# A change to a kernel

A Trainium2 kernel in raw Bass. Each change is traced through the code before it is run; then its result is given, and at the end why.

## The inputs

From the reference program:

~~~python
kernel_name = 'mk_vit_tower_d1_tok_img768_r4_37714f'
~~~

The reference program's inputs, by name, type and shape:

~~~text
x: float32 [64, 3, 112, 112]
L0_tok_ln1_g: float32 [3840]
L0_tok_ln1_b: float32 [3840]
L0_tok_w1: float32 [3840, 192]
L0_tok_b1: float32 [192]
L0_tok_ln2_g: float32 [960]
L0_tok_ln2_b: float32 [960]
L0_tok_w2: float32 [960, 192]
L0_tok_b2: float32 [192]
L0_attn_ln_g: float32 [192]
L0_attn_ln_b: float32 [192]
L0_attn_qw: float32 [192, 192]
L0_attn_qb: float32 [192]
L0_attn_kw: float32 [192, 192]
L0_attn_kb: float32 [192]
L0_attn_vw: float32 [192, 192]
L0_attn_vb: float32 [192]
L0_attn_inw: float32 [576, 192]
L0_attn_inb: float32 [576]
L0_attn_mow: float32 [192, 192]
L0_attn_mob: float32 [192]
L0_attn_ow: float32 [192, 192]
L0_attn_ob: float32 [192]
L0_ffn_norm1_w: float32 [192]
L0_ffn_norm1_b: float32 [192]
L0_ffn_qkv_w: float32 [576, 192]
L0_ffn_qkv_b: float32 [576]
L0_ffn_proj_w: float32 [192, 192]
L0_ffn_proj_b: float32 [192]
L0_ffn_norm2_w: float32 [192]
L0_ffn_norm2_b: float32 [192]
L0_ffn_w_gate: float32 [192, 8]
L0_ffn_W1: float32 [8, 192, 768]
L0_ffn_b1: float32 [8, 768]
L0_ffn_W2: float32 [8, 768, 192]
L0_ffn_b2: float32 [8, 192]
~~~

## The kernel

This version passes the check below. Parts that the changes do not touch are left out, as marked.

~~~python
from contextlib import ExitStack
import concourse.bass as bass
from concourse import mybir
F32 = mybir.dt.float32
BF16 = mybir.dt.bfloat16
I32 = mybir.dt.int32
U32 = mybir.dt.uint32
ALU = mybir.AluOpType
ACT = mybir.ActivationFunctionType
X = mybir.AxisListType.X
P = 128
B = 64
G = 7
T = G * G
D = 192
H2 = D // 2
EPS = 1e-5
CELL = 16
NC = 8
CH = 3
KC = CELL * CELL * CH // P
PATCH = 5 * CELL * CELL * CH
WAVE = PATCH // 4
NA = 7 * B
NB = 6 * B
WH = 6
WHD = D // WH
NWT = 11
POS = 66
FRONT = 0
STAT = 34
AH = 12
AHD = D // AH
NP = B // 2
E = 8
HID = 768
HC = HID // P
LOW = D - P
W1C = HID + HID // 2
ROWS = 128
NT = (2 * B * T + E * (ROWS - 1)) // ROWS
R = B * T + ROWS
DX = D + 1
NROW = E * R + ROWS
FAR = 1 << 20
TT = (T + 1) // 2
UNIT_AT = [(1, 2, 16), (2, 1, 16), (3, 0, 32)]
C_ID = 0
C_MK = C_ID + P
C_INV = C_MK + 10
C_SIX = C_INV + 4
C_KM = C_SIX + 2
C_NH = C_KM + 6
C_EPS = C_NH + 2
C_EI = C_EPS + 2
C_VAL = C_EI + E
C_ER = C_VAL + 2
C_J = C_ER + E
C_L8 = C_J + NT
C_TRI = C_L8 + E * E
C_ROW = C_TRI + P
C_SW = C_ROW + 2 * NP
C_SC = C_SW + 6 * STAT
NCONST = C_SC + 2
def run_slots(eng, n, depth, slot, unroll=2):
    def at(t, k, u, full):
        def item(lag):
            if not full and not 0 <= t - lag < n:
                return None
            return (t - lag, (u - lag) % unroll, k + (u - lag) // unroll)
        return item
    first = -(-(depth - 1) // unroll)
    last = n // unroll
# ... lines 74 to 80 left out
class Windows:
    def __init__(self, nc, ctx, sb, sem, A, const, ones, xnT, wqkv, colg, mowT, owT, hall, base_d, h2_d, pe1, pt1, pp, s):
        self.A = A
        self.nc, self.const, self.xnT, self.wqkv, self.colg, self.mowT, self.owT = nc, const, xnT, wqkv, colg, mowT, owT
        self.hall, self.base_d, self.h2_d, self.pe1, self.pt1, self.pp, self.s = hall, base_d, h2_d, pe1, pt1, pp, s
# ... lines 86 to 105 left out
    def gpsimd(self, pool):
        nc, xnT, stg = self.nc, self.xnT, self.stg
        pool.wait_ge(self.s["xh_out"], 24)
        def stage(i, u):
            if not (isinstance(i, int) and i < 2):
                pool.wait_ge(self.stg_used, i - 1)
            for h in range(2):
                src = xnT[:, h, bass.ds(FRONT + 6 * i, 6), :].rearrange("p (w s) b -> p s w b", s=3)
                last = nc.gpsimd.tensor_copy(stg[0:H2, u, h].rearrange("p s (w b) -> p s w b", w=2), src)
            last.then_inc(self.stg_set, 1)
        stage(1, 1)
        pool.wait_ge(self.pooled, 1)
        def add_up(i):
            pool.wait_ge(self.o_T, i)
            pool.wait_ge(self.w_pv, i + 1)
            nc.gpsimd.tensor_tensor(self.ob[:], self.pv[:, :, 0], self.pv[:, :, 1], ALU.add)
            pool.drain()
            nc.gpsimd.tensor_tensor(self.ob[:], self.ob[:], self.pv[:, :, 2], ALU.add).then_inc(self.w_o, 1)
# ... lines 124 to 131 left out
        def mix(item):
            i, u, _ = item(0)
            if u % 2 == 0:
                pool.wait_ge(self.mix_mm, i + 1)
                pool.wait_ge(self.acc_set, i + 1)
                nc.gpsimd.tensor_copy(self.st3[0:H2, u], self.accT[:, :, bass.ds(2 * i, 2), :].rearrange("p h t b -> p h (t b)")).then_inc(self.st3_set[0], 1)
        run_slots(pool, TT, 1, mix, 4)
    def tensor(self, pe):
        nc, mm = self.nc, self.nc.tensor.matmul
        pe1, pt1, pp, stg = self.pe1, self.pt1, self.pp, self.stg
        ident = self.const[:, C_ID:C_ID + P]
        pe.wait_ge(self.ones_row, 1)
        pe.wait_ge(self.stg0_set, 1)
        def qkv(i, u, s):
            if isinstance(i, int) and i == 0 and s < 2:
                pe.wait_ge(self.s["tok_free"], 26 + 2 * s)
            else:
                pe.wait_ge(self.qkv_out, 3 * i + s - 1)
            b = 2 * ((u + s) % 2)
            for n in range(2):
                mm(pe1[:, b + n, 0:288], stg[0:H2, u, 0, s], self.wqkv[0:H2, 0, n * 288:(n + 1) * 288], start=True, stop=False)
                last = mm(pe1[:, b + n, 0:288], stg[:, u, 1, s], self.wqkv[:, 1, n * 288:(n + 1) * 288], start=False, stop=True)
            last.then_inc(self.qkv_mm, 1)
            if s == 2:
                pe.drain().then_inc(self.stg_used, 1)
        def slot(item):
# ... lines 158 to 174 left out
            if c:
                i, u, _ = c
                pe.wait_ge(self.s["ow_ld"], 48)
                pe.wait_ge(self.o_out, i + 1)
                pe.wait_ge(self.so_out, i)
# ... lines 180 to 185 left out
        def mix(item):
            i, u, h = item(0)
            pe.wait_ge(self.st3_set[u % 2], 2 * h + u // 2 + 1)
            pe.wait_ge(self.h2_set, i + 1)
            mm(pe1[:, u, 0:D], self.st3[0:H2, u, 0], self.owT[0:H2, 0], start=True, stop=False)
            mm(pe1[:, u, 0:D], self.st3[:, u, 1], self.owT[:, 1], start=False, stop=True).then_inc(self.mix_mm, 1)
        run_slots(pe, TT, 1, mix, 4)
    def scalar(self, act):
        nc = self.nc
        pe1, pt1, pp, gall, colg = self.pe1, self.pt1, self.pp, self.gall, self.colg
        def gelus(parts):
            act.drain()
            for a, b in parts:
                part = gall[:, :, a:b].rearrange("p h t b -> p h (t b)")
                nc.scalar.activation(part, part, ACT.Gelu).then_inc(self.gelu_set, 1)
        act.wait_ge(self.s["tok_mm"], 25)
        for h in range(2):
            src = self.xnT[:, h, FRONT:FRONT + 6, :].rearrange("p (w s) b -> p s w b", s=3)
            last = nc.scalar.activation(self.stg[0:H2, 0, h].rearrange("p s (w b) -> p s w b", w=2), src, ACT.Copy)
        last.then_inc(self.stg0_set, 1)
        def qkv(i, u, s):
            if s == 0 and not (isinstance(i, int) and i < 2):
                act.wait_ge(self.qkv_free, i - 1)
            act.wait_ge(self.qkv_mm, 3 * i + s + 1)
            b = 2 * ((u + s) % 2)
            nc.scalar.activation(self.qkv[:, u, s].rearrange("p (n f) -> p n f", n=2), pe1[:, b:b + 2, 0:288], ACT.Copy).then_inc(self.qkv_out, 1)
        def slot(item):
            a, b, c = item(0), item(1), item(2)
            if a:
                qkv(*a[:2], 0)
            if a:
                qkv(*a[:2], 1)
            if b:
                i, u, _ = b
                act.wait_ge(self.w_sc, i + 1)
                nc.scalar.activation(self.ex[:], self.sc[:], ACT.Exp, scale=WHD ** -0.5).then_inc(self.w_ex, 1)
            if c:
                i, u, _ = c
                act.wait_ge(self.o_T, i + 1)
                nc.scalar.activation(self.oT[:], pt1[0:H2, :, 0:3 * P], ACT.Copy).then_inc(self.o_out, 1)
                if not a and not b:
                    gelus(((0, 16), (16, 32), (32, 48)))
            if a:
                qkv(*a[:2], 2)
            if c:
                i, u, _ = c
                act.wait_ge(self.so_mm, i + 1)
                for m in range(2):
                    dst = gall[:, m, bass.ds(6 * i, 6), :].rearrange("p (w s) b -> p s w b", s=3)
                    last = nc.scalar.activation(dst, pp[0:H2, m, 0:3 * P].rearrange("p (s w b) -> p s w b", s=3, w=2),
                                                ACT.Identity, bias=colg[:, m, 2:3])
                last.then_inc(self.so_out, 1)
        run_slots(act, NWT, 3, slot)
        gelus(((48, 66),))
        def mix(item):
            i, u, _ = item(0)
            if u % 2 == 1:
                act.wait_ge(self.mix_mm, i + 1)
                act.wait_ge(self.acc_set, i + 1)
                nc.scalar.activation(self.st3[0:H2, u], self.accT[:, :, bass.ds(2 * i, 2), :].rearrange("p h t b -> p h (t b)"), ACT.Copy).then_inc(self.st3_set[1], 1)
        run_slots(act, TT, 1, mix, 4)
    def set_ones_row(self, dve):
        self.nc.vector.memset(self.stg[H2:H2 + 1, :, 1].rearrange("p u s n -> p u (s n)"), 1.0).then_inc(self.ones_row, 1)
# ... lines 249 to 313 left out
        def mix(item):
            i, u, _ = item(0)
            dve.wait_ge(self.mix_mm, i + 5)
            row = self.hall[:, bass.ds(i, 1), :].rearrange("p o d -> p (o d)")
            v.tensor_tensor(row, row, self.pe1[:, u, 0:D], ALU.add).then_inc(self.h2_set, 1)
# ... lines 319 to 322 left out
        for dst, src in ((self.mowT[:], self.A["mowT"]), (self.owT[0:H2], self.A["owT"]), (self.owT[H2:H2 + 1, 1, :], self.A["ob"])):
# ... lines 324 to 335 left out
class Heads:
    def __init__(self, nc, ctx, sb, sem, A, const, ones, colg, x2, kbd, hall, h2_d, xs_d, yy_d, out, pe1, pt1, pp, s):
        self.nc, self.A, self.const, self.ones, self.colg, self.x2, self.kbd, self.hall = nc, A, const, ones, colg, x2, kbd, hall
        self.h2_d, self.xs_d, self.yy_d, self.out = h2_d, xs_d, yy_d, out
        self.pe1, self.pt1, self.pp, self.s = pe1, pt1, pp, s
# ... lines 341 to 369 left out
        self.idx = sb("idx", [P, 2], to=own)
# ... lines 371 to 375 left out
        self.dst = sb("dst", [P, 2, 2], I32, to=own)
# ... lines 377 to 406 left out
    def zero_tails(self, eng, experts):
        for e in experts:
            at = eng.value_load(self.meta[0:1, 2, e:e + 1], min_val=0, max_val=E * R - ROWS)
            eng.dma_start(self.xs_d[bass.ds(at, ROWS)], self.zero[:]).then_inc(self.zero_st, 16)
# ... lines 411 to 476 left out
        nc, v, st, const, hall, x2 = self.nc, self.nc.vector, self.st, self.const, self.hall, self.x2
        pe1, pp = self.pe1, self.pp
# ... lines 479 to 497 left out
        def row(t, i):
            return t[:, bass.ds(i, 1), :].rearrange("p o d -> p (o d)")
# ... lines 500 to 657 left out
        nc, f, pe1, pt1, pp, colg = self.nc, self.nc.scalar.activation, self.pe1, self.pt1, self.pp, self.colg
# ... lines 659 to 702 left out
        def expert(item):
            if not (b := item(1)):
                return
            i, u, h = b
            act.wait_ge(self.e_T, i + 3)
            f(self.xsT[:], pt1[:, u, 0:2 * ROWS].rearrange("p (h n) -> p h n", h=2), ACT.Copy).then_inc(self.e_xT, 1)
        def hidden(item):
            if not (b := item(2)):
                return
            i, u, h = b
            act.wait_ge(self.e_wc, i + 1)
            act.wait_ge(self.y_free, i + 1)
            act.wait_ge(self.e_h, i + 1)
            for c in range(HC):
                last = f(self.hT[:, u, c], pe1[:, 2 * u + c % 2, (c // 2) * ROWS:(c // 2 + 1) * ROWS], ACT.Gelu, bias=self.b1[:, u, c:c + 1])
                if c % 3 == 2:
                    last.then_inc(self.e_g, 1)
        def both(item):
            hidden(item)
            expert(item)
# ... lines 723 to 730 left out
        nc, mm, T_, pe1, pt1, pp = self.nc, self.nc.tensor.matmul, self.nc.tensor.transpose, self.pe1, self.pt1, self.pp
        ident, const = self.const[:, C_ID:C_ID + P], self.const
# ... lines 733 to 812 left out
                def chunk(n):
                    return pe1[:, 2 * u + n % 2, (n // 2) * ROWS:(n // 2 + 1) * ROWS]
# ... lines 815 to 835 left out
    def load_weights(self, sp):
        A = self.A
        for dst, src in ((self.wqk[0:H2], A["qkvT"]), (self.wqk[H2:H2 + 1, 1], A["qkvb"]), (self.wproj[0:H2], A["projT"]),
                         (self.wproj[H2:H2 + 1, 1], A["projb"]), (self.wgate[:], A["wgate"]), (self.n2[:, 0], A["n2"][0:1].to_broadcast([P, D])),
                         (self.n2[:, 1], A["n2"][1:2].to_broadcast([P, D]))):
            sp.dma_start(dst, src).then_inc(self.hw_ld, 16)
    def sync(self, sp):
        A, hall = self.A, self.hall
        sp.wait_ge(self.s["h2_st"], 160)
        starts = (0, NP // 16, NP // 4, NP // 2, NP)
        for g in range(4):
# ... lines 847 to 854 left out
        for dst, src in ((self.w1s[:], A["W1"].rearrange("e p f -> p e f")), (self.w2s[:], A["W2"].rearrange("e p c d -> p e (c d)")),
                         (self.b1s[:], A["b1"].rearrange("e p c -> p e c")),
                         (self.b2s[:].rearrange("p e d -> p (e d)"), A["b2"].rearrange("e d -> (e d)").unsqueeze(0).to_broadcast([P, E * D]))):
# ... lines 858 to 864 left out
        def slot(item):
            i, u, h = item(0)
            at = sp.value_load(self.meta[0:1, 1, bass.ds(i, 1)], min_val=0, max_val=E * R)
            sp.wait_ge(self.e_T, i + 1)
            sp.wait_ge(self.xs_used, i + 1)
            sp.dma_start(self.xs[:, u], self.xs_d[bass.ds(at, ROWS)]).then_inc(self.e_w[u], 16)
# ... lines 871 to 874 left out
        def load(n):
            for q in range(2):
                src = self.yy_d.rearrange("(i q t k) d -> q t i k d", q=2, t=B, k=2)[q, 0:T, 4 * n:4 * n + 4]
                sp.dma_start(self.yl[q * B:q * B + T, n % 4], src).then_inc(self.y_ld[n % 4], 16)
# ... lines 879 to 888 left out
def build(nc, A, out, stop=99):
    ctx = ExitStack()
    with ctx:
        def sem(name):
            return ctx.enter_context(nc.semaphore(name))
        def ps(name, shape):
            return ctx.enter_context(nc.psum_tensor(name, shape, F32))
        def sb(name, shape, dt=F32, to=None):
            return (to or ctx).enter_context(nc.sbuf_tensor(name, shape, dt))
        def dram(name, shape, dt=F32):
            return nc.dram_tensor(name, shape, dt, kind="Internal").ap()
# ... lines 900 to 903 left out
        const = sb("const", [P, NCONST])
        ones = sb("ones", [P, P])
        ident = const[:, C_ID:C_ID + P]
        wqkv = sb("wqkv", [H2 + 1, 2, 3 * D])
        colg = sb("colg", [H2, 2, 5])
# ... lines 909 to 914 left out
        wm = sb("wm", [P, 4, KC, D + 1], to=e1)
# ... lines 916 to 921 left out
        raw = sb("raw", [P, 8 * NA + 8 * NB], to=e1)
        sqs = sb("sqs", [P, 2, 2, NA], to=e1)
# ... lines 924 to 929 left out
        e0 = ExitStack()
        w1 = sb("w1", [P, 5, KC, D], to=e0)
        w2 = sb("w2", [P, 8, D], to=e0)
        gb = sb("gb", [P, 2, 38], to=e0)
        trow = sb("trow", [1, 2, D], to=e0)
        inw = sb("inw", [H2, 2, 3, D], to=e0)
        qkw = sb("qkw", [H2, 2, 3, D + 1], to=e0)
        inb = sb("inb", [H2 + 1, 3 * D], to=e0)
        cw1 = xm[:, 1, 0, :, 0:D]
        cw2 = xm[:, 1, 1, 0:2, 0:D]
        sums = xm[0:2, 1, 1, 2:4, 0:D]
        e0.close()
        wv = sb("wv", [P, 2, 2 * NA + 2 * NB], to=e1)
        wsq = sb("wsq", [P, 2, 2 * NA + 2 * NB], to=e1)
        wv6 = sb("wv6", [P, 6 * P], to=e1)
        wsq6 = sb("wsq6", [P, 6 * P], to=e1)
        sqt = sb("sqt", [P, KC * NA], to=e1)
        e1.close()
        pe1 = ps("pe1", [P, 4, 512])
        pt1 = ps("pt1", [P, 2, 512])
        pp = ps("pp", [P, 2, 512])
        c_ld, gb_ld, w_ld, w_ld2 = sem("c_ld"), sem("gb_ld"), sem("w_ld"), sem("w_ld2")
        w1_ld = [sem(f"w1_ld{n}") for n in range(5)]
        ones_set = sem("ones_set")
        wm_set, sum_mm, sums_set, bias_mm = sem("wm_set"), sem("sum_mm"), sem("sums_set"), sem("bias_mm")
        fold_mm, fold_out = sem("fold_mm"), sem("fold_out")
        x_ld = [sem("x_ld0"), sem("x_ld1"), sem("x_ld6")]
        raw_ld = sem("raw_ld")
        wave_set, wsq_set, sq_half, sq_free, sqs_set = sem("wave_set"), sem("wsq_set"), sem("sq_half"), sem("sq_free"), sem("sqs_set")
        tok_mm, tok_free = sem("tok_mm"), sem("tok_free")
        xh_set, xh_T, xh_out = sem("xh_set"), sem("xh_T"), sem("xh_out")
# ... lines 961 to 963 left out
        stat_mm, stat_out, rs_set = sem("stat_mm"), sem("stat_out"), sem("rs_set")
        bs_st = [sem(f"bs_st{n}") for n in range(4)]
        NTOK = 25
        s = {"xh_out": xh_out, "tok_mm": tok_mm, "tok_free": tok_free, "ow_ld": sem("ow_ld"), "base_ld": sem("base_ld"), "h2_st": sem("h2_st")}
        hall = sb("hall", [P, NP, D])
        mowT = sb("mowT", [H2, 2, D])
        owT = sb("owT", [H2 + 1, 2, D])
        wins = Windows(nc, ctx, sb, sem, A, const, ones, xnT, wqkv, colg, mowT, owT, hall, base_d, h2_d, pe1, pt1, pp, s) if stop >= 2 else None
        heads = Heads(nc, ctx, sb, sem, A, const, ones, colg, x2, kbd, hall, h2_d, xs_d, yy_d, out, pe1, pt1, pp, s) if stop >= 4 else None
        block = ctx.enter_context(nc.Block())
        def tile_of(r, pos):
            if pos == 3:
                return "last", 6, 14 * r + 6, 7
            i, j = (0, pos) if pos < 3 else (1, pos - 4)
            return i, 2 * j, 14 * r + 7 * i + 2 * j, 1
        eps_col = const[:, C_EPS:C_EPS + 1]
        def minus_half(n):
            return const[:, C_NH:C_NH + n]
        def back(r, pos, lag):
            if pos >= lag:
                return r, pos - lag
            return None if isinstance(r, int) and r == 0 else (r - 1, pos + 7 - lag)
        def number(tile):
            return 7 * tile[0] + tile[1]
        def is_last(tile):
            return isinstance(tile[0], int) and tile == (3, 3)
        def tiles(eng, slot, lags):
            for pos in range(7):
                slot(lambda lag, pos=pos: back(0, pos, lag))
            with eng.Fori(1, 3) as r:
                for pos in range(7):
                    slot(lambda lag, pos=pos, r=r: back(r, pos, lag))
            for pos in range(4 + lags):
                def at(lag, pos=pos):
                    tile = back(3, pos, lag)
                    return tile if tile[0] < 3 or tile[1] < 4 else None
                slot(at)
        @block.sync
        def _(sp):
            sp.dma_start(const[:], A["consts"]).then_inc(c_ld, 16)
            sp.dma_start(gb[:], A["gb"]).then_inc(gb_ld, 16)
            for s in (4, 0, 1, 2, 3):
                sp.dma_start(w1[:, s], A["w1"][:, s]).then_inc(w1_ld[s], 16)
            for dst, src in ((w2[:], A["w2"]), (trow[:], A["tok_b"])):
                sp.dma_start(dst, src).then_inc(w_ld, 16)
            for dst, src in ((inw[:], A["inw"]), (qkw[:], A["qkw"]), (inb[H2:H2 + 1, :], A["inb"]),
                             (colg[:], A["cols"])):
                sp.dma_start(dst, src).then_inc(w_ld2, 16)
            def load_x(i, b):
                if b < 2:
                    sp.dma_start(xm[:, b].rearrange("p a c n -> p a (c n)"), A["xm"][bass.ds(i, 2)].rearrange("a p f -> p a f")).then_inc(x_ld[b], 16)
                else:
                    sp.dma_start(x6[:].rearrange("p a c n -> p (a c n)"), A["x6"][bass.ds(i, 1)].rearrange("a p f -> p (a f)")).then_inc(x_ld[2], 16)
            def load_raw(i, b):
                if b < 2:
                    for src, f0, f1 in (("xwa", 0, 8 * NA), ("xwb", 8 * NA, 8 * NA + 8 * NB)):
                        sp.dma_start(raw[:, f0:f1].rearrange("p (a f) -> p a f", a=2), A[src][bass.ds(i, 2)].rearrange("a p f -> p a f")).then_inc(raw_ld, 16)
                else:
                    for f0, f1 in ((0, 2048), (2048, 3072)):
                        sp.dma_start(raw[:, f0:f1], A["xw6"][bass.ds(i, 1), :, f0:f1].rearrange("a p f -> p (a f)")).then_inc(raw_ld, 16)
            load_x(0, 0)
            load_raw(0, 0)
            sp.wait_ge(wave_set, 1)
            load_raw(0, 2)
            load_x(0, 2)
            def pair(r):
                sp.wait_ge(wave_set, 3 * r + 2)
                load_raw(2 * r + 1, 1)
                sp.wait_ge(tok_mm, 7 * r)
                load_x(2 * r + 1, 1)
                sp.wait_ge(wave_set, 3 * r + 3)
                load_raw(2 * r + 2, 0)
                sp.wait_ge(tok_mm, 7 * r + 3)
                load_x(2 * r + 2, 0)
                sp.wait_ge(tok_mm, 7 * r + 4)
                load_x(r + 1, 2)
                sp.wait_ge(wave_set, 3 * r + 4)
                load_raw(r + 1, 2)
            with sp.Fori(0, 3) as r:
                pair(r)
            sp.wait_ge(bs_set, 25)
            sp.dma_start(base_d[T - 1:T + 1].rearrange("t b d -> (t b) d"), bs[:, 3]).then_inc(bs_st[3], 16)
            if wins:
                wins.sync(sp, bs_st, heads)
# ... lines 1048 to 1053 left out
        def _(act):
            def squares(u, b, loads, a):
                act.wait_ge(x_ld[b], loads)
                act.wait_ge(sq_free, 2 * u + a + 1)
                src = xm[:, b, a].rearrange("p c n -> p (c n)") if b < 2 else x6[:, 2 * a:2 * a + 2].rearrange("p q c n -> p (q c n)")
                nc.scalar.activation(sqt[:, 0:src.shape[1]], src, ACT.Square).then_inc(sq_half, 1)
                if a == 1:
                    act.wait_ge(wave_set, u + 1)
                    nc.scalar.activation(wsq[:, b] if b < 2 else wsq6[:], wv[:, b] if b < 2 else wv6[:], ACT.Square).then_inc(wsq_set, 1)
            def store(tile):
                _, _, t0, dt = tile_of(*tile)
                k = tile[1] % 4
                if dt == 1:
                    act.dma_start(base_d[bass.ds(t0, 2)].rearrange("t b d -> (t b) d"), bs[:, k]).then_inc(bs_st[k], 16)
                else:
                    for q in range(2):
                        act.dma_start(base_d[bass.ds(t0 + q * dt, 1)].rearrange("t b d -> (t b) d"),
                                      bs[q * B:(q + 1) * B, k]).then_inc(bs_st[k], 16)
            def put_T(tile):
                n = number(tile)
                _, _, t0, dt = tile_of(*tile)
                act.wait_ge(xh_T, n + 1)
                for h in range(2):
                    src = pt1[0:H2, tile[1] % 2, h * P:(h + 1) * P].rearrange("p (t b) -> p t b", t=2)
                    for q in range(1 if dt == 1 else 2):
                        dst = xnT[:, h, bass.ds(FRONT + t0 + q * dt, 3 - dt if dt == 1 else 1), :]
                        last = nc.scalar.activation(dst, src if dt == 1 else src[:, q:q + 1, :], ACT.Identity,
                                                    bias=colg[:, h, 1:2], scale=colg[:, h, 0:1])
                last.then_inc(xh_out, 1)
            def stats(idx, b):
                act.wait_ge(stat_mm, idx + 1)
                nc.scalar.activation(rs[0:STAT, b], pp[0:STAT, 0, 0:NB], ACT.Copy)
                nc.scalar.activation(rs[B:B + STAT, b], pp[0:STAT, 0, B:NA], ACT.Copy).then_inc(stat_out, 1)
            act.wait_ge(wm_set, 1)
            act.wait_ge(fold_out, 1)
            act.wait_ge(rs_set, 1)
            squares(0, 0, 16, 0)
            squares(0, 0, 16, 1)
            squares(1, 2, 16, 0)
            def slot(at):
# ... lines 1094 to 1109 left out
                if (tile := at(2)):
                    n, k = number(tile), tile[1] % 4
                    act.wait_ge(bs_set, n + 1)
                    if not is_last(tile):
                        nc.scalar.activation(xh[:, k], xh[:, k], ACT.Copy, scale=st1[:, k, 11:12]).then_inc(xh_set, 1)
                        store(tile)
                if (tile := at(3)) and not is_last(tile):
                    put_T(tile)
            tiles(act, slot, 3)
            if wins:
                wins.scalar(act)
            if heads:
                heads.scalar(act)
        @block.gpsimd
        def _(pool):
            nc.gpsimd.memset(ones[:], 1.0).then_inc(ones_set, 1)
            nc.gpsimd.memset(rs[:], 0.0).then_inc(rs_set, 1)
            def add_squares(u, b, a):
# ... lines 1128 to 1140 left out
                if a == 1:
                    pool.drain().then_inc(sqs_set, 1)
            def root(n, k):
                pool.wait_ge(var_set, n + 1)
                nc.gpsimd.tensor_tensor(st1[:, k, 12:14], st1[:, k, 4:6], minus_half(2), ALU.pow).then_inc(var_r, 1)
# ... lines 1146 to 1163 left out
            def slot(at):
                if (tile := at(0)):
                    r, pos = tile
                    if isinstance(r, int) and r == 3:
                        if pos == 0:
                            pool.wait_ge(tok_mm, 18)
                            add_squares(10, 2, 0)
                            add_squares(10, 2, 1)
                    elif pos < 6:
                        u, b, _ = UNIT_AT[pos // 2]
                        pool.wait_ge(tok_mm, 7 * r + (0, 0, 3)[pos // 2])
                        add_squares(3 * r + u, b, pos % 2)
                    root(number(tile), pos % 4)
# ... lines 1177 to 1184 left out
        def _(dve):
            v = nc.vector
            v.memset(st1[0:1, 1, 14:15], 0.0).then_inc(tok_free, 3)
            dve.wait_ge(c_ld, 16)
            dve.wait_ge(gb_ld, 16)
# ... lines 1190 to 1195 left out
                dve.drain()
                v.scalar_tensor_tensor(wm[:, q, :, 0:D], cw1, const[:, C_MK + q:C_MK + q + 1], wm[:, q, :, 0:D], ALU.mult, ALU.add)
                v.tensor_scalar(wm[:, q, :, D:D + 1], const[:, C_MK + q:C_MK + q + 1].unsqueeze(1).to_broadcast([P, KC, 1]), 1.0, None, ALU.add)
            dve.wait_ge(w_ld, 16 * 2)
            v.tensor_tensor(cw2, w2[:, 6:8], gb[:, 0, 36:38].unsqueeze(2).to_broadcast([P, 2, D]), ALU.mult)
            v.tensor_tensor(ww[:, :, 0:D], w2[:, 0:6], gb[:, 0, 30:36].unsqueeze(2).to_broadcast([P, 6, D]), ALU.mult)
            dve.drain()
            for q in range(6):
                v.scalar_tensor_tensor(ww[:, q, 0:D], cw2[:, q // 4], const[:, C_MK + 4 + q:C_MK + 5 + q], ww[:, q, 0:D], ALU.mult, ALU.add)
            v.tensor_scalar(ww[:, :, D:D + 1], const[:, C_MK + 4:C_MK + 10].unsqueeze(2), 1.0, None, ALU.add)
            dve.drain().then_inc(wm_set, 1)
            dve.wait_ge(sum_mm, 1)
            v.tensor_copy(sums[:, 0], pp[0:2, 0, 0:D])
            v.tensor_copy(sums[:, 1], pp[0:2, 1, 0:D])
            dve.drain().then_inc(sums_set, 1)
            dve.wait_ge(fold_mm, 1)
            dve.wait_ge(w_ld2, 16 * 4)
            for h in range(2):
                v.tensor_copy(wqkv[0:H2, h, 0:2 * D], pe1[0:H2, 2 * h, 0:2 * D])
                v.tensor_copy(wqkv[0:H2, h, 2 * D:3 * D], pe1[0:H2, 2 * h + 1, 0:D])
            v.tensor_tensor(wqkv[H2:H2 + 1, 1, 0:2 * D], pt1[H2:H2 + 1, 0, 0:2 * D], inb[H2:H2 + 1, 0:2 * D], ALU.add)
            v.tensor_tensor(wqkv[H2:H2 + 1, 1, 2 * D:3 * D], pt1[H2:H2 + 1, 1, 0:D], inb[H2:H2 + 1, 2 * D:3 * D], ALU.add)
            dve.wait_ge(bias_mm, 1)
            v.tensor_copy(cb[:], pp[:, 0, 256:256 + D])
            v.tensor_copy(s1b[:], pp[:, 1, 0:D])
            v.tensor_copy(s2b[:], pp[:, 1, 256:256 + D])
            dve.drain().then_inc(fold_out, 1)
            def waves(u, b):
                dve.wait_ge(raw_ld, 32 * u + 32)
                parts = ((2, NA), (2, NB)) if b < 2 else ((4, P), (2, P))
                f0 = w0 = 0
                for rows, n in parts:
                    src = raw[:, f0:f0 + 4 * rows * n].rearrange("p (a k n) -> p a k n", a=rows, k=4)
                    w = (wv[:, b] if b < 2 else wv6[:])[:, w0:w0 + rows * n].rearrange("p (a n) -> p a n", a=rows)
                    v.tensor_tensor(w, src[:, :, 1], src[:, :, 2], ALU.add)
                    dve.drain()
                    v.tensor_tensor(w, w, src[:, :, 3], ALU.add)
                    dve.drain()
                    v.scalar_tensor_tensor(w, src[:, :, 0], 3.0, w, ALU.mult, ALU.subtract)
                    f0, w0 = f0 + 4 * rows * n, w0 + rows * n
                dve.drain().then_inc(wave_set, 1)
            def slot(at):
                t0, t1, t2 = at(0), at(1), at(2)
                if t0:
# ... lines 1240 to 1243 left out
                    elif pos in (0, 2, 4):
                        u, b, _ = UNIT_AT[pos // 2]
                        dve.wait_ge(tok_mm, 7 * r + (0, 0, 3)[pos // 2])
                        waves(3 * r + u, b)
                    st, y = st1[:, pos % 4], pe1[:, pos % 4]
# ... lines 1249 to 1258 left out
                if t2:
# ... lines 1260 to 1263 left out
                    if older:
                        dve.wait_ge(xh_T, number(older) + 1)
                    v.tensor_scalar(xh[:, k2], h2, s2[:, 8:9], s2[:, 10:11], ALU.subtract, ALU.mult)
                dve.drain()
# ... lines 1268 to 1277 left out
                if t0:
                    dve.wait_ge(tok_mm, number(t0) + 1)
                    v.tensor_tensor(m, stat, const[:, C_INV:C_INV + 4].rearrange("p (a c) -> p a c", a=2), ALU.mult)
                dve.drain()
# ... lines 1282 to 1286 left out
                if t1:
                    v.scalar_tensor_tensor(h1, y1[:, 256:256 + D], s1[:, 5:6], h1, ALU.mult, ALU.add).then_inc(tok_free, 1)
                if t0:
                    v.tensor_tensor(st[:, 4:6], e2, st[:, 4:6], ALU.subtract)
# ... lines 1291 to 1307 left out
        def _(pe):
# ... lines 1309 to 1312 left out
                pe.wait_ge(w1_ld[s], 16)
                for c in range(KC):
                    mm(pp[0:2, 0, 0:D], gb[:, :, s * KC + c], w1[:, s, c], start=(s == 4 and c == 0), stop=(s == 3 and c == KC - 1))
            pe.wait_ge(w_ld, 16 * 2)
            for n in range(8):
                k = 64 if n == 7 else P
                last = mm(pp[0:2, 1, 0:D], gb[0:k, :, 30 + n], w2[0:k, n], start=(n == 0), stop=(n == 7))
            last.then_inc(sum_mm, 1)
            pe.wait_ge(w_ld2, 16 * 4)
            for h in range(2):
                for g in range(3):
                    dst = pe1[0:H2, 2 * h + g // 2, (g % 2) * D:(g % 2) * D + D]
                    for m in range(2):
                        mm(dst, qkw[:, m, g, h * H2:(h + 1) * H2], inw[:, m, g], start=(m == 0), stop=(m == 1))
            for g in range(3):
                for m in range(2):
                    dst = pt1[H2:H2 + 1, g // 2, (g % 2) * D:(g % 2) * D + D]
                    last = mm(dst, qkw[:, m, g, D:D + 1], inw[:, m, g], start=(m == 0), stop=(m == 1))
            last.then_inc(fold_mm, 1)
            pe.wait_ge(sums_set, 1)
            row = [ident[0:2, n:n + 1].to_broadcast([2, P]) for n in range(2)]
            mm(pp[:, 0, 256:256 + D], row[1], sums[:, 0], start=True, stop=False)
            mm(pp[:, 0, 256:256 + D], row[1], sums[:, 1], start=False, stop=False)
            for n in range(2):
                mm(pp[:, 0, 256:256 + D], ones[0:1, :], trow[0:1, n], start=False, stop=(n == 1))
            mm(pp[:, 1, 0:D], row[0], sums[:, 0], start=True, stop=True)
            mm(pp[:, 1, 256:256 + D], row[0], sums[:, 1], start=True, stop=True).then_inc(bias_mm, 1)
            pe.wait_ge(fold_out, 1)
            def tokens(n, b, j0, k, unit):
                pe.wait_ge(tok_free, n + 1)
                y = pe1[:, k]
                def cell(q, c):
                    if b == 2:
                        return x6[:, q, c]
                    n0 = (j0 + q % 2) * B
                    return xm[:, b, q // 2, c, n0:n0 + P]
                def cell_squares(q):
                    if b == 2:
                        return sq6[:, q]
                    n0 = (j0 + q % 2) * B
                    return sqs[:, b, q // 2, n0:n0 + P]
                def wave(rows, col, q):
                    if b == 2:
                        return col[:, q * P:(q + 1) * P]
                    n0 = (q // 2) * NA + (j0 + q % 2) * B if q < 4 else 2 * NA + (q - 4) * NB + j0 * B
                    return rows[:, b, n0:n0 + P]
                if unit:
                    pe.wait_ge(x_ld[b], unit[1])
                for q in range(4):
                    if q == 2 and b < 2 and unit:
                        u, idx = unit[0], unit[2]
                        pe.wait_ge(sqs_set, u + 1)
                        pe.wait_ge(wsq_set, u + 1)
                        out, w = pp[0:STAT, 0], const[:, C_SW:C_SC].rearrange("p (a m) -> p a m", m=STAT)
                        for a in range(2):
                            mm(out[:, 0:NA], w[:, a], sqs[:, b, a], start=(a == 0), stop=False, skip_group_check=True)
                        for a in range(2):
                            mm(out[:, 0:NA], w[:, 2 + a], wsq[:, b, a * NA:(a + 1) * NA], start=False, stop=False, skip_group_check=True)
                        for a in range(2):
                            last = mm(out[:, 0:NB], w[:, 4 + a], wsq[:, b, 2 * NA + a * NB:2 * NA + (a + 1) * NB], start=False, stop=(a == 1), skip_group_check=True)
                        last.then_inc(stat_mm, 1)
                    for c in range(KC):
                        mm(y[:, 0:D + 1], cell(q, c), wm[:, q, c], start=(q + c == 0), stop=(q == 3 and c == KC - 1))
                if unit:
                    pe.wait_ge(wave_set, unit[0] + 1)
                for q in range(6):
                    mm(y[:, 256:256 + D + 1], wave(wv, wv6, q), ww[:, q], start=(q == 0), stop=(q == 5))
                if b < 2:
                    if unit:
                        pe.wait_ge(stat_out, unit[2] + 1)
                    stat = y.rearrange("p (a c) -> p a c", a=2)[:, :, D + 1]
                    mm(stat, rs[0:B + STAT, b, j0 * B:j0 * B + P], const[0:B + STAT, C_SC:C_SC + 2], start=True, stop=True).then_inc(tok_mm, 1)
                    return
                pe.wait_ge(wsq_set, unit[0] + 1)
                for q in range(6):
                    mm(y[:, 256 + D + 1:256 + D + 2], wave(wsq, wsq6, q), ww[:, q, D:D + 1], start=(q == 0), stop=(q == 5))
                pe.wait_ge(sqs_set, unit[0] + 1)
                for q in range(4):
                    last = mm(y[:, D + 1:D + 2], cell_squares(q), wm[:, q, 0, D:D + 1], start=(q == 0), stop=(q == 3))
                last.then_inc(tok_mm, 1)
            def transpose(tile):
                n = number(tile)
                pe.wait_ge(xh_set, n + 1)
                older = back(tile[0], tile[1], (1, 3, 2, 2, 2, 2, 2)[tile[1]])
                if older:
                    pe.wait_ge(xh_out, number(older) + 1)
                for h in range(2):
                    last = nc.tensor.transpose(pt1[0:H2, tile[1] % 2, h * P:(h + 1) * P],
                                               xh[:, tile[1] % 4, h * H2:(h + 1) * H2], ident)
                last.then_inc(xh_T, 1)
            def slot(at):
                if (tile := at(0)):
                    r, pos = tile
                    tail = isinstance(r, int) and r == 3
                    unit = {0: (3 * r, 16 * r + 16, 2 * r), 3: (3 * r + 1, 16 * r + 16, None), 4: (3 * r + 2, 16 * r + 16, 2 * r + 1)}.get(pos)
                    tokens(number(tile), 0 if pos < 3 else 2 if pos == 3 else 1, tile_of(r, pos)[1], pos % 4, unit)
                if (tile := at(3)) and not is_last(tile):
                    transpose(tile)
            tiles(pe, slot, 3)
# ... lines 1412 to 1424 left out
    rows = np.ascontiguousarray(m.transpose(0, 2, 3, 1, 4))
# ... lines 1426 to 1430 left out
    both = np.concatenate([low[:, :, :, 0:NC - 1], low[:, :, :, 1:NC]], 1)
# ... lines 1432 to 1441 left out
    def main_rows(a):
        n = a.shape[1]
        a = a.reshape(16, 16, 5, CH, n)
        out = []
        for s in (1, 2, 3, 4, 0):
            t = a[:, :, s]
            if s == 0:
                t = np.roll(t, (8, 8), (0, 1))
            t = t.reshape(2, 8, 2, 4, 2, CH, n).transpose(0, 2, 1, 3, 4, 5, 6)
            out.append(t.reshape(P, KC, n))
        return np.ascontiguousarray(np.stack(out, 1))
# ... lines 1453 to 1473 left out
    def halves(a):
        return np.ascontiguousarray(a.reshape(2, H2, -1).transpose(1, 0, 2))
# ... lines 1476 to 1479 left out
    cols = [f[n][:, None] for n in ("L0_attn_ln_g", "L0_attn_ln_b", "L0_attn_mob", "L0_ffn_norm1_w", "L0_ffn_norm1_b")]
# ... lines 1481 to 1531 left out
def kernel(**inputs):
    import numpy as np
    import concourse.bacc as bacc
    from concourse.bass_utils import run_bass_kernel_spmd
    nc = bacc.Bacc("TRN2", target_bir_lowering=False, num_devices=1)
    arrays = lay_out(inputs)
    aps = {n: nc.dram_tensor(f"in_{n}", a.shape, mybir.dt.from_np(a.dtype), kind="ExternalInput").ap() for n, a in arrays.items()}
    out = nc.dram_tensor("out", (B, T, D), F32, kind="ExternalOutput").ap()
    build(nc, aps, out)
    r = run_bass_kernel_spmd(nc, [{f"in_{n}": a for n, a in arrays.items()}], core_ids=[0])
    return r.results[0]["out"]
~~~

## The check

Each version is built for the chip and then run in the instruction-level simulator with its race detector on. The run must end, and the outputs must be finite and agree with the reference within bounds. A version can fail by a data race, a semaphore race, a deadlock, NaN or inf, wrong values, a read of memory that it has not written, or a refusal by the build. The simulator fills memory that was never written with NaN and refuses most reads of bytes that still belong to an earlier tile. The race detector takes semaphore waits and drains, with what follows from them, as order. Queue order serves between TensorE's matmuls and transposes, except in the row-tile case below; on another engine it does not order a compute instruction's write after an earlier compute instruction's read, whatever the distance. It also counts as data races, when nothing orders them, two engines on one PSUM bank and 32-partition quadrant, reads included; two matmuls from different row tiles of one tiling mode into one bank and quadrant; and two Pool instructions in which different Q7 cores both read or both write the same 16 partitions, the cores being counted from each operand's start partition. A wait on an engine's compute instruction covers its earlier compute instructions. Most reads of SBUF or PSUM bytes last written under another tensor's name are refused, padding included.

## Change 1, to the kernel above

~~~diff
--- before.py
+++ after.py
@@ -142,6 +142,7 @@
         ident = self.const[:, C_ID:C_ID + P]
         pe.wait_ge(self.ones_row, 1)
         pe.wait_ge(self.stg0_set, 1)
+        pe.wait_ge(self.s["fold_out"], 2)
         def qkv(i, u, s):
             if isinstance(i, int) and i == 0 and s < 2:
                 pe.wait_ge(self.s["tok_free"], 26 + 2 * s)
@@ -932,13 +933,13 @@
         w2 = sb("w2", [P, 8, D], to=e0)
         gb = sb("gb", [P, 2, 38], to=e0)
         trow = sb("trow", [1, 2, D], to=e0)
-        inw = sb("inw", [H2, 2, 3, D], to=e0)
-        qkw = sb("qkw", [H2, 2, 3, D + 1], to=e0)
-        inb = sb("inb", [H2 + 1, 3 * D], to=e0)
         cw1 = xm[:, 1, 0, :, 0:D]
         cw2 = xm[:, 1, 1, 0:2, 0:D]
         sums = xm[0:2, 1, 1, 2:4, 0:D]
         e0.close()
+        inw = raw[0:H2, 0:6 * D].rearrange("p (m g d) -> p m g d", m=2, g=3)
+        qkw = raw[0:H2, 6 * D:12 * D + 6].rearrange("p (m g d) -> p m g d", m=2, g=3)
+        inb = raw[0:1, 13 * D:16 * D]
         wv = sb("wv", [P, 2, 2 * NA + 2 * NB], to=e1)
         wsq = sb("wsq", [P, 2, 2 * NA + 2 * NB], to=e1)
         wv6 = sb("wv6", [P, 6 * P], to=e1)
@@ -952,7 +953,7 @@
         w1_ld = [sem(f"w1_ld{n}") for n in range(5)]
         ones_set = sem("ones_set")
         wm_set, sum_mm, sums_set, bias_mm = sem("wm_set"), sem("sum_mm"), sem("sums_set"), sem("bias_mm")
-        fold_mm, fold_out = sem("fold_mm"), sem("fold_out")
+        fold_mm, fold_out, bias_out = sem("fold_mm"), sem("fold_out"), sem("bias_out")
         x_ld = [sem("x_ld0"), sem("x_ld1"), sem("x_ld6")]
         raw_ld = sem("raw_ld")
         wave_set, wsq_set, sq_half, sq_free, sqs_set = sem("wave_set"), sem("wsq_set"), sem("sq_half"), sem("sq_free"), sem("sqs_set")
@@ -964,7 +965,7 @@
         stat_mm, stat_out, rs_set = sem("stat_mm"), sem("stat_out"), sem("rs_set")
         bs_st = [sem(f"bs_st{n}") for n in range(4)]
         NTOK = 25
-        s = {"xh_out": xh_out, "tok_mm": tok_mm, "tok_free": tok_free, "ow_ld": sem("ow_ld"), "base_ld": sem("base_ld"), "h2_st": sem("h2_st")}
+        s = {"xh_out": xh_out, "tok_mm": tok_mm, "fold_out": fold_out, "tok_free": tok_free, "ow_ld": sem("ow_ld"), "base_ld": sem("base_ld"), "h2_st": sem("h2_st")}
         hall = sb("hall", [P, NP, D])
         mowT = sb("mowT", [H2, 2, D])
         owT = sb("owT", [H2 + 1, 2, D])
@@ -1004,11 +1005,8 @@
             sp.dma_start(gb[:], A["gb"]).then_inc(gb_ld, 16)
             for s in (4, 0, 1, 2, 3):
                 sp.dma_start(w1[:, s], A["w1"][:, s]).then_inc(w1_ld[s], 16)
-            for dst, src in ((w2[:], A["w2"]), (trow[:], A["tok_b"])):
+            for dst, src in ((w2[:], A["w2"]), (trow[:], A["tok_b"]), (colg[:], A["cols"])):
                 sp.dma_start(dst, src).then_inc(w_ld, 16)
-            for dst, src in ((inw[:], A["inw"]), (qkw[:], A["qkw"]), (inb[H2:H2 + 1, :], A["inb"]),
-                             (colg[:], A["cols"])):
-                sp.dma_start(dst, src).then_inc(w_ld2, 16)
             def load_x(i, b):
                 if b < 2:
                     sp.dma_start(xm[:, b].rearrange("p a c n -> p a (c n)"), A["xm"][bass.ds(i, 2)].rearrange("a p f -> p a f")).then_inc(x_ld[b], 16)
@@ -1027,10 +1025,10 @@
             load_raw(0, 2)
             load_x(0, 2)
             def pair(r):
+                sp.wait_ge(tok_mm, 7 * r)
+                load_x(2 * r + 1, 1)
                 sp.wait_ge(wave_set, 3 * r + 2)
                 load_raw(2 * r + 1, 1)
-                sp.wait_ge(tok_mm, 7 * r)
-                load_x(2 * r + 1, 1)
                 sp.wait_ge(wave_set, 3 * r + 3)
                 load_raw(2 * r + 2, 0)
                 sp.wait_ge(tok_mm, 7 * r + 3)
@@ -1039,8 +1037,12 @@
                 load_x(r + 1, 2)
                 sp.wait_ge(wave_set, 3 * r + 4)
                 load_raw(r + 1, 2)
+            sp.wait_ge(bias_mm, 1)
             with sp.Fori(0, 3) as r:
                 pair(r)
+            sp.wait_ge(wave_set, 11)
+            for dst, src in ((inw, A["inw"]), (qkw, A["qkw"]), (inb, A["inb"])):
+                sp.dma_start(dst, src).then_inc(w_ld2, 16)
             sp.wait_ge(bs_set, 25)
             sp.dma_start(base_d[T - 1:T + 1].rearrange("t b d -> (t b) d"), bs[:, 3]).then_inc(bs_st[3], 16)
             if wins:
@@ -1084,8 +1086,13 @@
                 act.wait_ge(stat_mm, idx + 1)
                 nc.scalar.activation(rs[0:STAT, b], pp[0:STAT, 0, 0:NB], ACT.Copy)
                 nc.scalar.activation(rs[B:B + STAT, b], pp[0:STAT, 0, B:NA], ACT.Copy).then_inc(stat_out, 1)
-            act.wait_ge(wm_set, 1)
-            act.wait_ge(fold_out, 1)
+            def fold():
+                act.wait_ge(fold_mm, 1)
+                for h in range(2):
+                    rows = slice(0, H2 + h)
+                    nc.scalar.activation(wqkv[rows, h, 0:2 * D], pp[rows, h, 0:2 * D], ACT.Copy)
+                    nc.scalar.activation(wqkv[rows, h, 2 * D:3 * D], pe1[rows, 0, h * D:(h + 1) * D], ACT.Copy).then_inc(fold_out, 1)
+            act.wait_ge(w_ld, 16 * 3)
             act.wait_ge(rs_set, 1)
             squares(0, 0, 16, 0)
             squares(0, 0, 16, 1)
@@ -1115,6 +1122,8 @@
                         store(tile)
                 if (tile := at(3)) and not is_last(tile):
                     put_T(tile)
+                    if isinstance(tile[0], int) and tile == (3, 2):
+                        fold()
             tiles(act, slot, 3)
             if wins:
                 wins.scalar(act)
@@ -1196,7 +1205,7 @@
                 dve.drain()
                 v.scalar_tensor_tensor(wm[:, q, :, 0:D], cw1, const[:, C_MK + q:C_MK + q + 1], wm[:, q, :, 0:D], ALU.mult, ALU.add)
                 v.tensor_scalar(wm[:, q, :, D:D + 1], const[:, C_MK + q:C_MK + q + 1].unsqueeze(1).to_broadcast([P, KC, 1]), 1.0, None, ALU.add)
-            dve.wait_ge(w_ld, 16 * 2)
+            dve.wait_ge(w_ld, 16 * 3)
             v.tensor_tensor(cw2, w2[:, 6:8], gb[:, 0, 36:38].unsqueeze(2).to_broadcast([P, 2, D]), ALU.mult)
             v.tensor_tensor(ww[:, :, 0:D], w2[:, 0:6], gb[:, 0, 30:36].unsqueeze(2).to_broadcast([P, 6, D]), ALU.mult)
             dve.drain()
@@ -1208,18 +1217,11 @@
             v.tensor_copy(sums[:, 0], pp[0:2, 0, 0:D])
             v.tensor_copy(sums[:, 1], pp[0:2, 1, 0:D])
             dve.drain().then_inc(sums_set, 1)
-            dve.wait_ge(fold_mm, 1)
-            dve.wait_ge(w_ld2, 16 * 4)
-            for h in range(2):
-                v.tensor_copy(wqkv[0:H2, h, 0:2 * D], pe1[0:H2, 2 * h, 0:2 * D])
-                v.tensor_copy(wqkv[0:H2, h, 2 * D:3 * D], pe1[0:H2, 2 * h + 1, 0:D])
-            v.tensor_tensor(wqkv[H2:H2 + 1, 1, 0:2 * D], pt1[H2:H2 + 1, 0, 0:2 * D], inb[H2:H2 + 1, 0:2 * D], ALU.add)
-            v.tensor_tensor(wqkv[H2:H2 + 1, 1, 2 * D:3 * D], pt1[H2:H2 + 1, 1, 0:D], inb[H2:H2 + 1, 2 * D:3 * D], ALU.add)
             dve.wait_ge(bias_mm, 1)
             v.tensor_copy(cb[:], pp[:, 0, 256:256 + D])
             v.tensor_copy(s1b[:], pp[:, 1, 0:D])
             v.tensor_copy(s2b[:], pp[:, 1, 256:256 + D])
-            dve.drain().then_inc(fold_out, 1)
+            dve.drain().then_inc(bias_out, 1)
             def waves(u, b):
                 dve.wait_ge(raw_ld, 32 * u + 32)
                 parts = ((2, NA), (2, NB)) if b < 2 else ((4, P), (2, P))
@@ -1313,33 +1315,36 @@
                 pe.wait_ge(w1_ld[s], 16)
                 for c in range(KC):
                     mm(pp[0:2, 0, 0:D], gb[:, :, s * KC + c], w1[:, s, c], start=(s == 4 and c == 0), stop=(s == 3 and c == KC - 1))
-            pe.wait_ge(w_ld, 16 * 2)
+            pe.wait_ge(w_ld, 16 * 3)
             for n in range(8):
                 k = 64 if n == 7 else P
                 last = mm(pp[0:2, 1, 0:D], gb[0:k, :, 30 + n], w2[0:k, n], start=(n == 0), stop=(n == 7))
             last.then_inc(sum_mm, 1)
-            pe.wait_ge(w_ld2, 16 * 4)
-            for h in range(2):
+            def biases():
+                pe.wait_ge(sums_set, 1)
+                row = [ident[0:2, n:n + 1].to_broadcast([2, P]) for n in range(2)]
+                mm(pp[:, 0, 256:256 + D], row[1], sums[:, 0], start=True, stop=False)
+                mm(pp[:, 0, 256:256 + D], row[1], sums[:, 1], start=False, stop=False)
+                for n in range(2):
+                    mm(pp[:, 0, 256:256 + D], ones[0:1, :], trow[0:1, n], start=False, stop=(n == 1))
+                mm(pp[:, 1, 0:D], row[0], sums[:, 0], start=True, stop=True)
+                mm(pp[:, 1, 256:256 + D], row[0], sums[:, 1], start=True, stop=True).then_inc(bias_mm, 1)
+            def fold():
+                pe.wait_ge(w_ld2, 16 * 3)
+                pe.wait_ge(stat_out, 7)
+                pe.wait_ge(tok_free, 25)
+                for h in range(2):
+                    for g in range(3):
+                        dst = pp[0:H2, h, g * D:(g + 1) * D] if g < 2 else pe1[0:H2, 0, h * D:(h + 1) * D]
+                        for m in range(2):
+                            mm(dst, qkw[:, m, g, h * H2:(h + 1) * H2], inw[:, m, g], start=(m == 0), stop=(m == 1), skip_group_check=True)
                 for g in range(3):
-                    dst = pe1[0:H2, 2 * h + g // 2, (g % 2) * D:(g % 2) * D + D]
+                    dst = pp[H2:H2 + 1, 1, g * D:(g + 1) * D] if g < 2 else pe1[H2:H2 + 1, 0, D:2 * D]
                     for m in range(2):
-                        mm(dst, qkw[:, m, g, h * H2:(h + 1) * H2], inw[:, m, g], start=(m == 0), stop=(m == 1))
-            for g in range(3):
-                for m in range(2):
-                    dst = pt1[H2:H2 + 1, g // 2, (g % 2) * D:(g % 2) * D + D]
-                    last = mm(dst, qkw[:, m, g, D:D + 1], inw[:, m, g], start=(m == 0), stop=(m == 1))
-            last.then_inc(fold_mm, 1)
-            pe.wait_ge(sums_set, 1)
-            row = [ident[0:2, n:n + 1].to_broadcast([2, P]) for n in range(2)]
-            mm(pp[:, 0, 256:256 + D], row[1], sums[:, 0], start=True, stop=False)
-            mm(pp[:, 0, 256:256 + D], row[1], sums[:, 1], start=False, stop=False)
-            for n in range(2):
-                mm(pp[:, 0, 256:256 + D], ones[0:1, :], trow[0:1, n], start=False, stop=(n == 1))
-            mm(pp[:, 1, 0:D], row[0], sums[:, 0], start=True, stop=True)
-            mm(pp[:, 1, 256:256 + D], row[0], sums[:, 1], start=True, stop=True).then_inc(bias_mm, 1)
-            pe.wait_ge(fold_out, 1)
-            def tokens(n, b, j0, k, unit):
-                pe.wait_ge(tok_free, n + 1)
+                        mm(dst, qkw[:, m, g, D:D + 1], inw[:, m, g], start=(m == 0), stop=False, skip_group_check=True)
+                    last = mm(dst, ones[0:1, 0:1], inb[:, g * D:(g + 1) * D], start=False, stop=True, skip_group_check=True)
+                last.then_inc(fold_mm, 1)
+            def tokens(n, b, j0, k, unit, parts="mw"):
                 y = pe1[:, k]
                 def cell(q, c):
                     if b == 2:
@@ -1356,23 +1361,33 @@
                         return col[:, q * P:(q + 1) * P]
                     n0 = (q // 2) * NA + (j0 + q % 2) * B if q < 4 else 2 * NA + (q - 4) * NB + j0 * B
                     return rows[:, b, n0:n0 + P]
-                if unit:
-                    pe.wait_ge(x_ld[b], unit[1])
-                for q in range(4):
-                    if q == 2 and b < 2 and unit:
-                        u, idx = unit[0], unit[2]
-                        pe.wait_ge(sqs_set, u + 1)
-                        pe.wait_ge(wsq_set, u + 1)
-                        out, w = pp[0:STAT, 0], const[:, C_SW:C_SC].rearrange("p (a m) -> p a m", m=STAT)
-                        for a in range(2):
-                            mm(out[:, 0:NA], w[:, a], sqs[:, b, a], start=(a == 0), stop=False, skip_group_check=True)
-                        for a in range(2):
-                            mm(out[:, 0:NA], w[:, 2 + a], wsq[:, b, a * NA:(a + 1) * NA], start=False, stop=False, skip_group_check=True)
-                        for a in range(2):
-                            last = mm(out[:, 0:NB], w[:, 4 + a], wsq[:, b, 2 * NA + a * NB:2 * NA + (a + 1) * NB], start=False, stop=(a == 1), skip_group_check=True)
-                        last.then_inc(stat_mm, 1)
-                    for c in range(KC):
-                        mm(y[:, 0:D + 1], cell(q, c), wm[:, q, c], start=(q + c == 0), stop=(q == 3 and c == KC - 1))
+                def unit_stats():
+                    u, idx = unit[0], unit[2]
+                    pe.wait_ge(sqs_set, u + 1)
+                    pe.wait_ge(wsq_set, u + 1)
+                    out, w = pp[0:STAT, 0], const[:, C_SW:C_SC].rearrange("p (a m) -> p a m", m=STAT)
+                    for a in range(2):
+                        mm(out[:, 0:NA], w[:, a], sqs[:, b, a], start=(a == 0), stop=False, skip_group_check=True)
+                    for a in range(2):
+                        mm(out[:, 0:NA], w[:, 2 + a], wsq[:, b, a * NA:(a + 1) * NA], start=False, stop=False, skip_group_check=True)
+                    for a in range(2):
+                        last = mm(out[:, 0:NB], w[:, 4 + a], wsq[:, b, 2 * NA + a * NB:2 * NA + (a + 1) * NB], start=False, stop=(a == 1), skip_group_check=True)
+                    last.then_inc(stat_mm, 1)
+                first = unit and unit[2] is not None and isinstance(n, int) and n == 0
+                if "m" in parts:
+                    pe.wait_ge(tok_free, n + 1)
+                    if unit:
+                        pe.wait_ge(x_ld[b], unit[1])
+                    for q in range(4):
+                        if q == 2 and b < 2 and unit and not first:
+                            unit_stats()
+                        for c in range(KC):
+                            mm(y[:, 0:D + 1], cell(q, c), wm[:, q, c], start=(q + c == 0), stop=(q == 3 and c == KC - 1))
+                if "w" not in parts:
+                    return
+                if first:
+                    pe.wait_ge(bias_out, 1)
+                    unit_stats()
                 if unit:
                     pe.wait_ge(wave_set, unit[0] + 1)
                 for q in range(6):
@@ -1405,7 +1420,18 @@
                     r, pos = tile
                     tail = isinstance(r, int) and r == 3
                     unit = {0: (3 * r, 16 * r + 16, 2 * r), 3: (3 * r + 1, 16 * r + 16, None), 4: (3 * r + 2, 16 * r + 16, 2 * r + 1)}.get(pos)
-                    tokens(number(tile), 0 if pos < 3 else 2 if pos == 3 else 1, tile_of(r, pos)[1], pos % 4, unit)
+                    if isinstance(r, int) and r == 0 and pos < 3:
+                        if pos == 0:
+                            pe.wait_ge(wm_set, 1)
+                            tokens(0, 0, 0, 0, unit, "m")
+                            biases()
+                            for part in "mw":
+                                for n in range(part == "m", 3):
+                                    tokens(n, 0, 2 * n, n, unit if n == 0 else None, part)
+                    else:
+                        tokens(number(tile), 0 if pos < 3 else 2 if pos == 3 else 1, tile_of(r, pos)[1], pos % 4, unit)
+                    if tail and pos == 3:
+                        fold()
                 if (tile := at(3)) and not is_last(tile):
                     transpose(tile)
             tiles(pe, slot, 3)
~~~

### Trace

1. Hunks in order.
 - `Windows.tensor` gains `pe.wait_ge(self.s["fold_out"], 2)`.
 - `inw`, `qkw`, `inb` leave stack `e0` and become views of `raw`; `inb` moves from partition 96 to 0.
 - New semaphore `bias_out`; `s` gains `fold_out`.
 - `colg` moves from `w_ld2` to `w_ld` (total 48).
 - In `pair`, `load_x(2r+1, 1)` goes ahead of `load_raw`. A `bias_mm` wait precedes the loop, and the three fold loads follow `wave_set` 11.
 - ACT loses the `wm_set` and `fold_out` waits, gains `w_ld` 48 and a `fold()` after `put_T` of (3,2).
 - DVE loses the fold copies; its drain now increments `bias_out`.
 - PE: `biases()`, `fold()` into `pp` banks 0 and 1 and `pe1` bank 0, `tokens` split into "m" and "w", first three tiles reordered.

2. View sizes. `raw` has 8*448 + 8*384 = 6656 columns. `inw` takes 0..1152, `qkw` 1152..2310 (2*3*193 = 1158), `inb` 2496..3072. They are disjoint and in bounds, and have the old shapes. The bytes are written and read under the name `raw`.

3. Does the smaller `e0` change what overlaps it? `w1` is 23040 bytes, `w2` 6144, `gb` 304, `trow` 1536: about 31024. After the close, `wv` takes 0..13312, `wsq` ..26624, `wv6` ..29696, `wsq6` ..32768, `sqt` 32768..43520. So `sqt` no longer meets any `e0` tensor. That matters because ACT's first `squares` now writes `sqt` without waiting for the fold. `wv` is written by DVE after `bias_mm`, which covers PE's reads of `w1`, `w2`, `gb`, `trow`; DVE's own reads are behind drains. `wsq` is written by ACT after `wave_set` 1, which follows that. The removed ACT waits are replaced where needed.

4. Other uses of the removed ACT waits: `colg` in `put_T` needs its load, and `w_ld` 48 is the total of three DMAs, so no partial count can satisfy it. DVE and PE also wait for 48.

5. Is `xm[:, 1]` overwritten too early? It holds `cw1`, `cw2`, `sums`. `sp.wait_ge(bias_mm, 1)` follows PE's reads of `sums`; PE waited on `sums_set`, a DVE drain after the `cw` reads. At r=1 the load needs `tok_mm` 7: tiles 4 to 6 done, and tile 4's statistics waited on `sqs_set` 3, so the squares of unit 2 were read. At r=2, `tok_mm` 14 and `sqs_set` 6. Ordered.

6. Can the swapped order in `pair` deadlock? At r=1, sync waits for `tok_mm` 7 before raw unit 5. Tiles 0..6 need units 0..2, whose loads are earlier. DVE's unit 5 wave itself waits on `tok_mm` 7r, so nothing earlier needs that load. At r=2, tiles up to 13 need unit 5, loaded in trip 1. At r=0 the waits are `bias_mm`, `tok_mm` 0, then `wave_set` 2. No cycle.

7. PE start. Sums go first and `sum_mm` is incremented. `wm_set` needs only DVE and loads. Tile 0 "m" needs `tok_free` 1 (DVE's memset gives 3) and `x_ld[0]` 16. `biases()` needs `sums_set`, which needs `sum_mm`. Tiles 1 and 2 "m" need `tok_free` 2 and 3, already present. Tile 0 "w" then waits `bias_out` 1, which DVE gives after reading `pp`, before `unit_stats` overwrites `pp` bank 0. That needs `sqs_set` 1 and `wsq_set` 1; the latter needs `wave_set` 1, whose DVE work depends on `bias_mm` already issued. The call giving wave unit 0 is in left-out lines, unchanged. `tok_mm` rises 1, 2, 3 in tile order. No circular wait.

8. Do the split groups lose data? "m" writes columns 0..193 of bank k and closes; the wave products of "w" start at 256, and its statistics matmul writes columns 193 and 449. Its `start` clears bits, not data, so closed sums survive. Tiles 0, 1, 2 use three different `pe1` banks. `first` is false for r=3 because n=21, and for loop trips because n is no int. Transposes start only at pos 3, so the skipped slots 1 and 2 lose nothing.

9. Raw reuse at the end. Units are 0, then 3r+1..3r+3 for r=0..2 (1..9), then 10: eleven waves. `wave_set` 11 is a DVE drain after the last read of `raw`, and each wave waited for its `raw_ld` count. The fold DMAs are ordered after reads and earlier writes. PE waits `w_ld2` 48, the new total.

10. `fold()` on PE after tile 24. `stat_out` 7: indices 0..6, and tile 21 already waited for it. `tok_free` 25 = 3 + 22, so tiles 0..21 are released; tile 21 (pos 0) is the last user of `pe1` bank 0. Tile 24 already needed that count, and `wave_set` 11, so no new wait depends on later transposes. `pp` bank 1 was last read before `bias_out`.

11. Layout and groups. Main products go to `pp[0:96, h, 0:384]` and `pe1[0:96, 0, h*192:...]`, each bank within 512 columns. Bias rows are on partition 96, quadrant 3, so their `start` does not touch quadrants 0 to 2. Groups in a bank run one after another. The bias adds `ones[0:1, 0:1]` times `inb`, both from partition 0, and all fold operands start at row 0, so no different row tiles meet. ACT reads rows 0:96 for h=0 and 0:97 for h=1, matching every written row and column.

12. After the fold: ACT increments `fold_out` per h; PE's window code waits for 2 before rewriting `pe1` bank 0 and reading `wqkv`. ACT's `fold_mm` wait comes at slot (3,5), after transposes that PE issues after its fold; nothing PE awaits before the fold sits behind it.

13. Does a window tensor overwrite `raw` before PE's fold has read it? `e1` is closed, so later tensors reuse its space. Pool waits `xh_out` 24, which follows PE's transpose of tile 23, issued after the fold. ACT waited `fold_mm`. In the printed lines Sync waits only `bs_set` 25, which does not follow the fold. Its visible targets `hall`, `mowT`, `owT` total 27648 bytes. `wm` takes 18528 and `xm` 43008, so if `xm` sits in `e1` between `wm` and `raw`, they end short of `raw`; that line is left out. DVE's ones row is on partition 96, outside the 96 rows read. Other sync targets, such as `load_weights`, have unseen issue points, so this stays a residual risk.

14. Weighing: no cycle, lost group or uncovered read appears in printed lines. The riskiest access is the late read of `raw` by the fold. Its load is closed by `sp.wait_ge(wave_set, 11)` and `pe.wait_ge(w_ld2, 16 * 3)`, its results by `pe.wait_ge(self.s["fold_out"], 2)`. A race with an unseen window load is the likeliest failure. The forecast is a pass.

Verdict before the run: it passes the check (chance of passing: 77 in 100).

### Result

The version passed the check. It also gave the right result on a Trainium2 chip.

## Why change 1 passed

A near version failed with a data race:

~~~text
PsumBankConflict: PSUM bank conflict (core 0): PE WRITE(pt1) and the earlier Activation READ(pt1) both use PSUM bank 4, partitions 0-31, and nothing orders them: the earlier instruction is Activation instruction #142 and engine PE is only synchronized with Activation instructions through #135.
Prior Instruction I-762 : ACT Activation out=[dt.float32@xnT_set+6720:[[8448, 96], [1, 128]]] in=[dt.float32@pt1_set+128:[[1024, 96], [1, 128]], dt.float32@colg_set+6:[[10, 96], [1, 1]], dt.float32@colg_set+5:[[10, 96], [1, 1]], 0] func=ActivationFunctionType.Identity  update:S[xh_out]++1
[cut]
~~~

From that version to this one:

~~~diff
--- before.py
+++ after.py
@@ -143,4 +143,5 @@
         pe.wait_ge(self.ones_row, 1)
         pe.wait_ge(self.stg0_set, 1)
+        pe.wait_ge(self.s["fold_out"], 2)
         def qkv(i, u, s):
             if isinstance(i, int) and i == 0 and s < 2:
@@ -965,5 +966,5 @@
         bs_st = [sem(f"bs_st{n}") for n in range(4)]
         NTOK = 25
-        s = {"xh_out": xh_out, "tok_mm": tok_mm, "tok_free": tok_free, "ow_ld": sem("ow_ld"), "base_ld": sem("base_ld"), "h2_st": sem("h2_st")}
+        s = {"xh_out": xh_out, "tok_mm": tok_mm, "fold_out": fold_out, "tok_free": tok_free, "ow_ld": sem("ow_ld"), "base_ld": sem("base_ld"), "h2_st": sem("h2_st")}
         hall = sb("hall", [P, NP, D])
         mowT = sb("mowT", [H2, 2, D])
@@ -1091,5 +1092,5 @@
                     rows = slice(0, H2 + h)
                     nc.scalar.activation(wqkv[rows, h, 0:2 * D], pp[rows, h, 0:2 * D], ACT.Copy)
-                    nc.scalar.activation(wqkv[rows, h, 2 * D:3 * D], pt1[rows, h, 256:256 + D], ACT.Copy).then_inc(fold_out, 1)
+                    nc.scalar.activation(wqkv[rows, h, 2 * D:3 * D], pe1[rows, 0, h * D:(h + 1) * D], ACT.Copy).then_inc(fold_out, 1)
             act.wait_ge(w_ld, 16 * 3)
             act.wait_ge(rs_set, 1)
@@ -1332,11 +1333,12 @@
                 pe.wait_ge(w_ld2, 16 * 3)
                 pe.wait_ge(stat_out, 7)
+                pe.wait_ge(tok_free, 25)
                 for h in range(2):
                     for g in range(3):
-                        dst = pp[0:H2, h, g * D:(g + 1) * D] if g < 2 else pt1[0:H2, h, 256:256 + D]
+                        dst = pp[0:H2, h, g * D:(g + 1) * D] if g < 2 else pe1[0:H2, 0, h * D:(h + 1) * D]
                         for m in range(2):
                             mm(dst, qkw[:, m, g, h * H2:(h + 1) * H2], inw[:, m, g], start=(m == 0), stop=(m == 1), skip_group_check=True)
                 for g in range(3):
-                    dst = pp[H2:H2 + 1, 1, g * D:(g + 1) * D] if g < 2 else pt1[H2:H2 + 1, 1, 256:256 + D]
+                    dst = pp[H2:H2 + 1, 1, g * D:(g + 1) * D] if g < 2 else pe1[H2:H2 + 1, 0, D:2 * D]
                     for m in range(2):
                         mm(dst, qkw[:, m, g, D:D + 1], inw[:, m, g], start=(m == 0), stop=False, skip_group_check=True)
~~~

The easiest place to break was the choice of PSUM banks for the late fold on PE, while the token tail is still draining. The message states the rule: PE and Activation may not use one bank and 32-partition quadrant unless something orders them. The Trainium skill also describes such collisions as hardware errors.

In the near version the third product went to `pt1[0:H2, h, 256:256 + D]`. The named ACT read has offset 128 in `pt1`, so h=1 of the first `pt1` bank, and it writes `xnT` at 6720 = 4224 + 39*64. Position 39 is tile (2,6), number 20: that is `put_T` of tile 20. At PE's fold the last transpose issued was tile 20's, and its wait was only for `xh_out` 19. Nothing told PE that ACT had read tile 20. Distinct columns did not help, since the bank is shared.

This version writes `pe1[0:H2, 0, h * D:(h + 1) * D]`. Bank 0 of `pe1` was last used by tile 21, whose release is 3 + 22 = 25, which `pe.wait_ge(tok_free, 25)` requires; tile 24's own wait already required it. Afterwards the windows rewrite that bank behind `pe.wait_ge(self.s["fold_out"], 2)`. `stg0_set`, an ACT increment that comes later in ACT's order than the fold, likely orders this as well (not run without the line).

The trace in hindsight. Step 10 decided it: tile 21 is the last user of `pe1` bank 0 and `tok_free` 25 releases it; step 12 closed the later rewrite. Two phrases are false. Step 2, "have the old shapes": `inb` was [97, 576] and is now [1, 576]. Step 13, "Sync waits only `bs_set` 25": the printed code also has `sp.wait_ge(wave_set, 11)` before it, though that does not follow the fold either. Step 14 ranked the `raw` read as riskiest; the near run points instead at the fold's PSUM bank. Step 13 rested on left-out lines about window loads; the pass shows no race there in the simulator, and the chip run gave the right result.

To carry over. When a matmul is moved late into a pipelined kernel, check for each PSUM bank it writes that a wait on PE covers the last reader of that bank and quadrant, even where the columns differ.
